# A change to a kernel

A Trainium2 kernel in Tile. Each change is traced through the code before it is run; then its result is given, and at the end why.

## The kernel

This version passes the check below.

~~~python
from contextlib import ExitStack
import concourse.bass as bass
import concourse.tile as tile
from concourse import mybir
from concourse.masks import make_identity, make_upper_triangular
from concourse._compat import with_exitstack
FP = mybir.dt.float32
I32 = mybir.dt.int32
AF = mybir.ActivationFunctionType
ALU = mybir.AluOpType
AX = mybir.AxisListType
@with_exitstack
def kernel_body(
    ctx: ExitStack,
    tc: tile.TileContext,
    x: bass.AP,
    w_qkva: bass.AP,
    gamma: bass.AP,
    router_w: bass.AP,
    w0: bass.AP,
    w1: bass.AP,
    wo: bass.AP,
    out: bass.AP,
):
    nc = tc.nc
    P = 128
    B, N, D = x.shape
    NE, _, H = w0.shape
    KC = D // P
    G, S = B, N
    CAP = (int(2.0 * S / NE) + 3) // 4 * 4
    NH = CAP // P
    U = 512
    UT = U // P
    UPG = S // U
    TPG = S // P
    NC_H = -(-H // P)
    HS = [min(P, H - c * P) for c in range(NC_H)]
    HF = H // P
    EPS = 1e-5
    GB = 2
    NB = G // GB
    T = GB * TPG
    UB = GB * UPG
    NS = -(-NC_H // 2)
    SW = [min(2 * P, H - s * 2 * P) for s in range(NS)]
    const = ctx.enter_context(tc.tile_pool(name="const", bufs=1))
    wpool = ctx.enter_context(tc.tile_pool(name="weights", bufs=8))
    pa = ctx.enter_context(tc.tile_pool(name="tokens", bufs=1))
    pg = ctx.enter_context(tc.tile_pool(name="gate", bufs=1))
    route = ctx.enter_context(tc.tile_pool(name="route", bufs=2))
    pb = ctx.enter_context(tc.tile_pool(name="experts", bufs=2))
    dram = ctx.enter_context(tc.tile_pool(name="dram", bufs=1, space=bass.MemoryType.DRAM))
    psum = ctx.enter_context(tc.tile_pool(name="psum", bufs=1, space=bass.MemoryType.PSUM))
    def ps_h(name):
        return psum.tile([P, 512], FP, tag="ps_h", name=name, bufs=4)
    def ps_y(name):
        return psum.tile([P, 512], FP, tag="ps_y", name=name, bufs=2)
    def ps_a(name):
        return psum.tile([P, 512], FP, tag="ps_a", name=name, bufs=2)
    gam = const.tile([P, KC], FP, tag="gam", name="gam")
    nc.scalar.dma_start(gam, gamma.rearrange("(c p) -> p c", p=P))
    wr = const.tile([P, KC, NE], FP, tag="wr", name="wr")
    nc.scalar.dma_start(wr, router_w.rearrange("(c p) e -> p c e", p=P))
    wq_sb = pa.tile([P, 3 * KC, D], FP, tag="wq_sb", name="wq_sb")
    nc.scalar.dma_start(wq_sb, w_qkva.rearrange("(c p) d -> p c d", p=P))
    def load_x(u):
        b, hf = divmod(u, UPG)
        t = pa.tile([P, UT, D], FP, tag="xt", name=f"xt{u}", bufs=4)
        nc.sync.dma_start(t, x[b, hf * U : (hf + 1) * U, :].rearrange("(i p) d -> p i d", p=P))
        return t
    def load_w(b, e, s):
        lo, w = s * 2 * P, SW[s]
        a = wpool.tile([P, 2, KC, 2 * P], FP, tag="w01", name=f"w01_{b}_{e}_{s}")
        nc.sync.dma_start(a[:, 0, :, :w], w0[e, :, lo : lo + w].rearrange("(k p) h -> p k h", p=P))
        nc.sync.dma_start(a[:, 1, :, :w], w1[e, :, lo : lo + w].rearrange("(k p) h -> p k h", p=P))
        return a
    def load_wo(b, e, s):
        lo, w = s * 2 * P, SW[s]
        o = wpool.tile([P, 2, D], FP, tag="wo", name=f"wo_{b}_{e}_{s}")
        if w == 2 * P:
            nc.sync.dma_start(o, wo[e, lo : lo + w, :].rearrange("(c p) d -> p c d", p=P))
        else:
            nc.sync.dma_start(o[:w, 0, :], wo[e, lo : lo + w, :])
        return o
    def load_expert(b, e):
        return [load_w(b, e, s) for s in range(NS)], [load_wo(b, e, s) for s in range(NS)]
    xts = {u: load_x(u) for u in range(3)}
    ident = const.tile([P, P], FP, tag="ident", name="ident")
    make_identity(nc, ident)
    before = const.tile([P, P], FP, tag="before", name="before")
    make_upper_triangular(nc, before, val=1.0, diag=False)
    ones = const.tile([P, P], FP, tag="ones", name="ones")
    nc.gpsimd.memset(ones, 1.0)
    slots = const.tile([P, CAP], FP, tag="slots", name="slots")
    nc.gpsimd.iota(slots, pattern=[[1, CAP]], base=0, channel_multiplier=0,
                   allow_small_or_imprecise_dtypes=True)
    desc = const.tile([P, NE], FP, tag="desc", name="desc")
    nc.gpsimd.iota(desc, pattern=[[-1, NE]], base=NE, channel_multiplier=0,
                   allow_small_or_imprecise_dtypes=True)
    rows = const.tile([P, TPG], FP, tag="rows", name="rows")
    nc.gpsimd.iota(rows, pattern=[[P, TPG]], base=0, channel_multiplier=1,
                   allow_small_or_imprecise_dtypes=True)
    powers = const.tile([P, 2, UT], FP, tag="powers", name="powers")
    nc.gpsimd.memset(powers[:, 0, :], -0.5)
    nc.gpsimd.memset(powers[:, 1, :], 0.5)
    wT = const.tile([P, KC, 3 * D], FP, tag="wT", name="wT")
    for k in range(KC):
        for half in range(2):
            pw = ps_h(f"pw_{k}_{half}")
            for c in range(3):
                nc.tensor.transpose(
                    pw[:, c * P : (c + 1) * P],
                    wq_sb[:, half * 3 + c, k * P : (k + 1) * P],
                    ident,
                )
            nc.vector.tensor_scalar(
                wT[:, k, half * 3 * P : (half + 1) * 3 * P], pw[:, : 3 * P],
                gam[:, k : k + 1], None, ALU.mult,
            )
    xn_d = [dram.tile([S, D], FP, tag=f"xn{g}", name=f"xn{g}") for g in range(G)]
    y_d = [dram.tile([NE * CAP, D], FP, tag=f"y{g}", name=f"y{g}") for g in range(G)]
    x1_d = [dram.tile([U, D], FP, tag=f"x1{u}", name=f"x1{u}") for u in range(G * UPG)]
    logits, gates, yrow, tok = {}, {}, {}, {}
    def moments(src, nm):
        st = pa.tile([P, UT, 6], FP, tag="bst", name=f"bst_{nm}", bufs=2)
        mv = pa.tile([P, UT, 2], FP, tag="bmv", name=f"bmv_{nm}", bufs=2)
        for i in range(UT):
            nc.vector.bn_stats(st[:, i, :], src[:, i, :])
            nc.vector.bn_aggr(mv[:, i, :], st[:, i, :])
        rs = pa.tile([P, UT], FP, tag="brs", name=f"brs_{nm}", bufs=2)
        nc.gpsimd.tensor_scalar(rs, mv[:, :, 1], EPS, None, ALU.add)
        nc.gpsimd.tensor_tensor(rs, rs, powers[:, 0, :], ALU.pow)
        return mv, rs
    def scale_rows(dst, src, mv, rs):
        for i in range(UT):
            nc.vector.tensor_scalar(
                dst[:, i, :], src[:, i, :], mv[:, i, 0:1], rs[:, i : i + 1],
                ALU.subtract, ALU.mult,
            )
    def to_channels(dst, src, nm, ps):
        for k in range(KC):
            pt = ps(f"pt_{nm}_{k}")
            for i in range(UT):
                nc.tensor.transpose(
                    pt[:, i * P : (i + 1) * P], src[:, i, k * P : (k + 1) * P], ident
                )
            nc.scalar.copy(dst[:, k, :], pt)
    carry = {}
    def unit_steps(u, ps_1, ps_2):
        b, hf = divmod(u, UPG)
        t = {}
        def norms():
            if u not in xts:
                xts[u] = load_x(u)
            xt = xts[u]
            mv, rs = moments(xt, f"a{u}")
            rn = pa.tile([P, UT], FP, tag="rn", name=f"rn_{u}", bufs=2)
            nc.gpsimd.tensor_tensor(rn, mv[:, :, 1], powers[:, 1, :], ALU.pow)
            nc.gpsimd.tensor_tensor(rn, rn, rs, ALU.mult)
            nc.gpsimd.tensor_scalar(rn, rn, float(D) ** 0.5, 1e-12, ALU.mult, ALU.max)
            nc.vector.reciprocal(rn, rn)
            nc.vector.scalar_tensor_tensor(rs, rs, float(D) ** 0.5, rn, ALU.mult, ALU.mult)
            h = pa.tile([P, UT, D], FP, tag="h", name=f"h_{u}", bufs=2)
            scale_rows(h, xt, mv, rs)
            t["h"] = h
        def h_channels():
            t["hT"] = pa.tile([P, KC, U], FP, tag="hT", name=f"hT_{u}", bufs=2)
            to_channels(t["hT"], t["h"], f"h{u}", ps_1)
            t["oT"] = pa.tile([P, KC, U], FP, tag="oT", name=f"oT_{u}")
        def project(c, nm):
            pp = ps_2(f"p{nm}_{u}_{c}")
            for k in range(KC):
                nc.tensor.matmul(
                    pp, lhsT=wT[:, k, c * P : (c + 1) * P], rhs=t["hT"][:, k, :],
                    start=(k == 0), stop=(k == KC - 1),
                )
            return pp
        def gate_a(c):
            ap = project(2 * KC + c, "a")
            t["at", c] = pa.tile([P, U], FP, tag="at", name=f"at_{u}_{c}", bufs=2)
            nc.scalar.activation(t["at", c], ap, AF.Sigmoid)
        def scan(c):
            kvp = project(KC + c, "kv")
            y = pa.tile([P, U], FP, tag=f"y{c}", name=f"y_{u}_{c}", bufs=2)
            first = 0.0 if hf == 0 else carry[c][:, U - 1 : U]
            nc.vector.tensor_tensor_scan(y, t["at", c], kvp, first, ALU.mult, ALU.add)
            carry[c] = y
        def mix(c):
            qp = project(c, "q")
            nc.vector.tensor_tensor(t["oT"][:, c, :], qp, carry[c], ALU.mult)
        def to_tokens(j):
            po = ps_1(f"po_{u}_{j}")
            for i in range(2):
                for c in range(KC):
                    nc.tensor.transpose(
                        po[:, i * D + c * P : i * D + (c + 1) * P],
                        t["oT"][:, c, (2 * j + i) * P : (2 * j + i + 1) * P],
                        ident,
                    )
            xs = xts[u][:, 2 * j : 2 * j + 2, :].rearrange("p i d -> p (i d)")
            nc.vector.tensor_tensor(xs, po, xs, ALU.add)
        def second_norm():
            xt = xts.pop(u)
            nc.sync.dma_start(x1_d[u].rearrange("(i p) d -> p i d", p=P), xt)
            mv, rs = moments(xt, f"f{u}")
            xn = pa.tile([P, UT, D], FP, tag="xn", name=f"xn_{u}", bufs=2)
            scale_rows(xn, xt, mv, rs)
            nc.sync.dma_start(
                xn_d[b][hf * U : (hf + 1) * U, :].rearrange("(i p) d -> p i d", p=P), xn
            )
            t["xn"] = xn
        def x_channels():
            t["xnT"] = pa.tile([P, KC, U], FP, tag="xnT", name=f"xnT_{u}")
            to_channels(t["xnT"], t["xn"], f"x{u}", ps_1)
        def router():
            blk, ub = divmod(u, UB)
            if ub == 0:
                logits[blk] = route.tile([P, T, NE], FP, tag="logits", name=f"logits{blk}", bufs=1)
            pl = ps_1(f"pl_{u}")
            for i in range(UT):
                for k in range(KC):
                    nc.tensor.matmul(
                        pl[:, i * NE : (i + 1) * NE],
                        lhsT=t["xnT"][:, k, i * P : (i + 1) * P], rhs=wr[:, k, :],
                        start=(k == 0), stop=(k == KC - 1),
                    )
            nc.scalar.copy(
                logits[blk][:, ub * UT : (ub + 1) * UT, :].rearrange("p i e -> p (i e)"),
                pl[:, : UT * NE],
            )
        first = [norms, h_channels]
        mixer = [f for c in range(KC) for f in (
            lambda c=c: gate_a(c), lambda c=c: scan(c), lambda c=c: mix(c))]
        mixer += [lambda: to_tokens(0), lambda: to_tokens(1)]
        return first, mixer, [second_norm, x_channels, router]
    def gate_steps(n):
        V = nc.vector
        tt = V.tensor_tensor
        v = {}
        def over_e(a):
            return a.unsqueeze(2).to_broadcast([P, T, NE])
        def ten(tag, shape):
            v[tag] = pg.tile(shape, FP, tag=tag, name=f"{tag}_{n}")
            return v[tag]
        def softmax():
            gates[n] = route.tile([P, 2, T], FP, tag="gates", name=f"gates{n}", bufs=2)
            yrow[n] = route.tile([P, 2, T], I32, tag="yrow", name=f"yrow{n}", bufs=2)
            tok[n] = route.tile([P, GB, NH, NE], I32, tag="tok", name=f"tok{n}", bufs=2)
            L = logits[n]
            raw = ten("raw", [P, T, NE])
            red = ten("red", [P, T])
            V.tensor_reduce(red, L, AX.X, ALU.max)
            tt(raw, L, over_e(red), ALU.subtract)
            nc.scalar.activation(raw, raw, AF.Exp)
            V.tensor_reduce(red, raw, AX.X, ALU.add)
            V.reciprocal(red, red)
            tt(raw, raw, over_e(red), ALU.mult)
        def top2():
            raw = v["raw"]
            gt = ten("gt", [P, 2, T])
            ms = ten("ms", [P, 2, T])
            m = ten("m", [P, 2, T, NE])
            sc = ten("sc", [P, T, NE])
            for r in range(2):
                V.tensor_reduce(gt[:, r, :], raw, AX.X, ALU.max)
                tt(sc, raw, over_e(gt[:, r, :]), ALU.is_equal)
                tt(sc, sc, desc.unsqueeze(1).to_broadcast([P, T, NE]), ALU.mult)
                V.tensor_reduce(ms[:, r, :], sc, AX.X, ALU.max)
                tt(m[:, r], sc, over_e(ms[:, r, :]), ALU.is_equal)
                if r == 0:
                    V.tensor_scalar(sc, m[:, 0], -1.0, 1.0, ALU.mult, ALU.add)
                    tt(raw, raw, sc, ALU.mult)
        def counts():
            m = v["m"]
            mg = m.rearrange("p r (g j) e -> p r g j e", g=GB)
            mc = ten("mc", [P, 2, GB, TPG + 1, NE])
            V.memset(mc[:, :, :, 0, :], 0.0)
            for j in range(TPG):
                tt(mc[:, :, :, j + 1, :], mc[:, :, :, j, :], mg[:, :, :, j, :], ALU.add)
            pos_ps = ps_a(f"pos_{n}")[:, : 2 * T * NE]
            v["pos_ps"] = pos_ps
            nc.tensor.matmul(pos_ps, lhsT=before, rhs=m.rearrange("p r t e -> p (r t e)"),
                             start=True, stop=False)
            nc.tensor.matmul(pos_ps, lhsT=ones, rhs=mc[:, :, :, :TPG, :], start=False, stop=True)
            cnt_ps = ps_a(f"cnt_{n}")
            nc.tensor.matmul(cnt_ps[:, : GB * NE], lhsT=ones, rhs=mc[:, 0, :, TPG, :],
                             start=True, stop=True)
            cnt = ten("cnt", [P, GB, NE])
            V.tensor_scalar(cnt.rearrange("p g e -> p (g e)"), cnt_ps[:, : GB * NE],
                            float(CAP), None, ALU.min)
        def places():
            m, cnt, gt, ms = v["m"], v["cnt"], v["gt"], v["ms"]
            pm = ten("pm", [P, 2, T, NE])
            pv = v["pos_ps"].rearrange("p (r t e) -> p r t e", r=2, e=NE)
            tt(pm[:, 0], pv[:, 0], m[:, 0], ALU.mult)
            tt(
                pm[:, 1].rearrange("p (g j) e -> p g j e", g=GB),
                pv[:, 1].rearrange("p (g j) e -> p g j e", g=GB),
                cnt.unsqueeze(2).to_broadcast([P, GB, TPG, NE]),
                ALU.add,
            )
            tt(pm[:, 1], pm[:, 1], m[:, 1], ALU.mult)
            pos = ten("pos", [P, 2, T])
            V.tensor_reduce(pos, pm, AX.X, ALU.add)
            keep = ten("keep", [P, 2, T])
            V.tensor_scalar(keep, pos, float(CAP), None, ALU.is_lt)
            tt(pos, pos, keep, ALU.mult)
            tt(gates[n], gt, keep, ALU.mult)
            V.tensor_scalar(ms, ms, float(-CAP), float(NE * CAP), ALU.mult, ALU.add)
            tt(yrow[n], ms, pos, ALU.add)
            for r in range(2):
                tt(
                    keep[:, r].rearrange("p (g j) -> p g j", g=GB),
                    keep[:, r].rearrange("p (g j) -> p g j", g=GB),
                    rows.unsqueeze(1).to_broadcast([P, GB, TPG]),
                    ALU.mult,
                )
                tt(pm[:, r], m[:, r], over_e(keep[:, r, :]), ALU.mult)
        def tokens(gl, part):
            pm, pos = v["pm"], v["pos"]
            if part == 0:
                v["ptok"] = ps_a(f"ptok_{n}_{gl}")
            ptok = v["ptok"]
            for q in range(part * 4, part * 4 + 4):
                r, j = divmod(q, TPG)
                t = gl * TPG + j
                at = pg.tile([P, CAP], FP, tag="oneh", name=f"oneh_{n}_{gl}_{q}", bufs=4)
                V.tensor_scalar(at, slots, pos[:, r, t : t + 1], None, ALU.is_equal)
                nc.tensor.matmul(
                    ptok[:NE, :CAP], lhsT=pm[:, r, t, :], rhs=at,
                    start=(q == 0), stop=(q == 2 * TPG - 1),
                )
            if part < 3:
                return
            te = pg.tile([NE, CAP], FP, tag="te", name=f"te_{n}_{gl}", bufs=2)
            nc.scalar.copy(te, ptok[:NE, :CAP])
            pk = ps_a(f"pk_{n}_{gl}")
            for hh in range(NH):
                nc.tensor.transpose(
                    pk[:, hh * NE : (hh + 1) * NE], te[:, hh * P : (hh + 1) * P], ident[:NE, :NE]
                )
            V.tensor_copy(tok[n][:, gl].rearrange("p h e -> p (h e)"), pk[:, : NH * NE])
        steps = [softmax, top2, counts, places]
        return steps + [lambda gl=gl, q=q: tokens(gl, q) for gl in range(GB) for q in range(4)]
    def combine_steps(n):
        steps = []
        xs = {}
        def tile_of(u, i):
            b, hf = divmod(u, UPG)
            if i == 0:
                xs[u] = pb.tile([P, UT, D], FP, tag="xc", name=f"xc{u}", bufs=2)
                nc.sync.dma_start(xs[u], x1_d[u].rearrange("(i p) d -> p i d", p=P))
            t = (u - n * UB) * UT + i
            for r in range(2):
                yg = pb.tile([P, D], FP, tag="yg", name=f"yg_{u}_{i}_{r}", bufs=6)
                nc.gpsimd.indirect_dma_start(
                    out=yg, out_offset=None, in_=y_d[b][:, :],
                    in_offset=bass.IndirectOffsetOnAxis(ap=yrow[n][:, r, t : t + 1], axis=0),
                )
                nc.vector.scalar_tensor_tensor(
                    xs[u][:, i, :], yg, gates[n][:, r, t : t + 1], xs[u][:, i, :],
                    ALU.mult, ALU.add,
                )
            if i == UT - 1:
                nc.sync.dma_start(
                    out[b, hf * U : (hf + 1) * U, :].rearrange("(i p) d -> p i d", p=P), xs[u]
                )
        for u in range(n * UB, (n + 1) * UB):
            steps += [lambda u=u, i=i: tile_of(u, i) for i in range(UT)]
        return steps
    def gather_unit(n, e):
        xs = []
        for q in range(GB * NH):
            gl, hh = divmod(q, NH)
            xg = pb.tile([P, D], FP, tag="xg", name=f"xg_{n}_{e}_{q}", bufs=8)
            nc.gpsimd.indirect_dma_start(
                out=xg, out_offset=None, in_=xn_d[n * GB + gl][:, :],
                in_offset=bass.IndirectOffsetOnAxis(ap=tok[n][:, gl, hh, e : e + 1], axis=0),
            )
            xs.append(xg)
        return xs
    def run_block(n, aside):
        calls, total = [0], len(aside)
        n_calls = NE * (NS + 2) - 8
        def pump():
            calls[0] += 1
            due = -(-total * calls[0] // n_calls)
            while aside and total - len(aside) < due:
                aside.pop(0)()
        for e in range(NE):
            ws, wos = weights.pop((n, e))
            xs = ahead.pop((n, e))
            xT = pb.tile([P, KC, U], FP, tag="xT", name=f"xT_{n}_{e}")
            for k in range(KC):
                pt = ps_y(f"px_{n}_{e}_{k}")
                for q in range(UT):
                    nc.tensor.transpose(
                        pt[:, q * P : (q + 1) * P], xs[q][:, k * P : (k + 1) * P], ident
                    )
                nc.vector.tensor_copy(xT[:, k, :], pt)
            if e + 1 < NE:
                ahead[n, e + 1] = gather_unit(n, e + 1)
                weights[n, e + 1] = load_expert(n, e + 1)
            elif n + 1 < NB:
                weights[n + 1, 0] = load_expert(n + 1, 0)
            hid = []
            for c in range(NC_H):
                hs, s, i = HS[c], c // 2, c % 2
                hp = []
                for r in range(2):
                    pp = ps_h(f"ph_{n}_{e}_{c}_{r}")
                    for k in range(KC):
                        nc.tensor.matmul(
                            pp[:hs, :], lhsT=ws[s][:, r, k, i * P : i * P + hs], rhs=xT[:, k, :],
                            start=(k == 0), stop=(k == KC - 1),
                        )
                    hp.append(pp)
                gl = pb.tile([P, U], FP, tag="gl", name=f"gl_{n}_{e}_{c}")
                nc.scalar.activation(gl[:hs, :], hp[0][:hs, :], AF.Gelu_apprx_tanh)
                ht = pb.tile([P, U], FP, tag="hid", name=f"hid_{n}_{e}_{c}", bufs=14)
                nc.vector.tensor_tensor(ht[:hs, :], hp[1][:hs, :], gl[:hs, :], ALU.mult)
                hid.append(ht)
                if c % 2 == 0:
                    pump()
            for gl in range(GB):
                g = n * GB + gl
                po = ps_y(f"py_{n}_{e}_{gl}")
                for hh in range(NH):
                    q = gl * NH + hh
                    for c in range(NC_H):
                        hs = HS[c]
                        nc.tensor.matmul(
                            po[:, hh * D : (hh + 1) * D],
                            lhsT=hid[c][:hs, q * P : (q + 1) * P], rhs=wos[c // 2][:hs, c % 2, :],
                            start=(c == 0), stop=(c == NC_H - 1),
                        )
                ot = pb.tile([P, NH, D], FP, tag="ot", name=f"ot_{n}_{e}_{gl}")
                nc.scalar.copy(ot.rearrange("p h d -> p (h d)"), po)
                nc.sync.dma_start(
                    y_d[g][e * CAP : (e + 1) * CAP, :].rearrange("(h p) d -> p h d", p=P), ot
                )
                pump()
        while aside:
            aside.pop(0)()
    def block_steps(n, ps_1, ps_2):
        parts = [unit_steps(u, ps_1, ps_2) for u in range(n * UB, (n + 1) * UB)]
        steps = list(parts[0][0])
        for i, (_, mixer, tail) in enumerate(parts):
            ahead_ = list(parts[i + 1][0]) if i + 1 < len(parts) else []
            steps += mixer[:3] + ahead_[:1] + mixer[3:] + ahead_[1:] + tail
        return steps + gate_steps(n)
    for f in block_steps(0, ps_y, ps_h):
        f()
    weights = {(0, 0): load_expert(0, 0)}
    ahead = {(0, 0): gather_unit(0, 0)}
    for n in range(NB):
        aside, late = [], []
        if n + 1 < NB:
            aside = block_steps(n + 1, ps_a, ps_a)
            aside.append(lambda n=n: ahead.update({(n + 1, 0): gather_unit(n + 1, 0)}))
        if n > 0:
            late = combine_steps(n - 1)
        order = [((i + 0.5) / len(a), i, f) for a in (aside, late) for i, f in enumerate(a)]
        run_block(n, [f for _, _, f in sorted(order, key=lambda x: x[0])])
    for f in combine_steps(NB - 1):
        f()
_INS = ['L0_attn_x', 'L0_attn_w_qkva', 'L0_attn_gamma', 'L0_ffn_router_w',
        'L0_ffn_w0_kernel', 'L0_ffn_w1_kernel', 'L0_ffn_wo_kernel']
_OUTS = [((8, 1024, 256), 'float32')]
def kernel(**inputs):
    import numpy as _np
    import concourse.bacc as _bacc
    import concourse.tile as _tile
    from concourse import mybir as _mybir
    from concourse.bass_utils import run_bass_kernel_spmd as _run
    nc = _bacc.Bacc("TRN2", target_bir_lowering=False, num_devices=1)
    arrays, args = {}, []
    for name in _INS:
        a = _np.ascontiguousarray(inputs[name])
        arrays[f"in_{name}_dram"] = a
        args.append(nc.dram_tensor(f"in_{name}_dram", a.shape, _mybir.dt.from_np(a.dtype), kind="ExternalInput").ap())
    for i, (shape, dtype) in enumerate(_OUTS):
        dt = _mybir.dt.from_np(_np.dtype(dtype))
        args.append(nc.dram_tensor(f"out_{i}_dram", shape, dt, kind="ExternalOutput").ap())
    with _tile.TileContext(nc) as tc:
        kernel_body(tc, *args)
    r = _run(nc, [arrays], core_ids=[0])
    got = tuple(r.results[0][f"out_{i}_dram"] for i in range(len(_OUTS)))
    return got[0]
~~~

## The check

Each version is built for the chip and then run in the instruction-level simulator with its race detector on. The run must end, and the outputs must be finite and agree with the reference within bounds. A version can fail by a data race, a semaphore race, a deadlock, NaN or inf, wrong values, a read of memory that it has not written, or a refusal by the build. The simulator fills memory that was never written with NaN and refuses most reads of bytes that still belong to an earlier tile. Tile gives a tile its slot at its first write; tiles of one tag take their slots in the order in which the code first writes them, while other ready work may be reordered; a deadlock over slots is found when the kernel is built.

## Change 1, to the kernel above

~~~diff
--- before.py
+++ after.py
@@ -52,12 +52,15 @@
     pb = ctx.enter_context(tc.tile_pool(name="experts", bufs=2))
     dram = ctx.enter_context(tc.tile_pool(name="dram", bufs=1, space=bass.MemoryType.DRAM))
     psum = ctx.enter_context(tc.tile_pool(name="psum", bufs=1, space=bass.MemoryType.PSUM))
-    def ps_h(name):
-        return psum.tile([P, 512], FP, tag="ps_h", name=name, bufs=4)
-    def ps_y(name):
-        return psum.tile([P, 512], FP, tag="ps_y", name=name, bufs=2)
+    BANKS = {"z": 2, "pa": 1, "pb": 1, "py": 2, "aside": 2}
+    def bank(tag, name):
+        return psum.tile([P, 512], FP, tag=tag, name=name, bufs=BANKS[tag])
     def ps_a(name):
-        return psum.tile([P, 512], FP, tag="ps_a", name=name, bufs=2)
+        return bank("aside", name)
+    turn = [0]
+    def ps_first(name):
+        turn[0] += 1
+        return bank(("z", "py", "pa", "z", "py", "pb")[turn[0] % 6], name)
     gam = const.tile([P, KC], FP, tag="gam", name="gam")
     nc.scalar.dma_start(gam, gamma.rearrange("(c p) -> p c", p=P))
     wr = const.tile([P, KC, NE], FP, tag="wr", name="wr")
@@ -66,7 +69,7 @@
     nc.scalar.dma_start(wq_sb, w_qkva.rearrange("(c p) d -> p c d", p=P))
     def load_x(u):
         b, hf = divmod(u, UPG)
-        t = pa.tile([P, UT, D], FP, tag="xt", name=f"xt{u}", bufs=4)
+        t = pa.tile([P, UT, D], FP, tag="xt", name=f"xt{u}", bufs=3)
         nc.sync.dma_start(t, x[b, hf * U : (hf + 1) * U, :].rearrange("(i p) d -> p i d", p=P))
         return t
     def load_w(b, e, s):
@@ -83,8 +86,6 @@
         else:
             nc.sync.dma_start(o[:w, 0, :], wo[e, lo : lo + w, :])
         return o
-    def load_expert(b, e):
-        return [load_w(b, e, s) for s in range(NS)], [load_wo(b, e, s) for s in range(NS)]
     xts = {u: load_x(u) for u in range(3)}
     ident = const.tile([P, P], FP, tag="ident", name="ident")
     make_identity(nc, ident)
@@ -107,7 +108,7 @@
     wT = const.tile([P, KC, 3 * D], FP, tag="wT", name="wT")
     for k in range(KC):
         for half in range(2):
-            pw = ps_h(f"pw_{k}_{half}")
+            pw = ps_first(f"pw_{k}_{half}")
             for c in range(3):
                 nc.tensor.transpose(
                     pw[:, c * P : (c + 1) * P],
@@ -138,38 +139,39 @@
                 dst[:, i, :], src[:, i, :], mv[:, i, 0:1], rs[:, i : i + 1],
                 ALU.subtract, ALU.mult,
             )
-    def to_channels(dst, src, nm, ps):
-        for k in range(KC):
-            pt = ps(f"pt_{nm}_{k}")
-            for i in range(UT):
-                nc.tensor.transpose(
-                    pt[:, i * P : (i + 1) * P], src[:, i, k * P : (k + 1) * P], ident
-                )
-            nc.scalar.copy(dst[:, k, :], pt)
+    def to_channels(dst, src, k, nm, ps):
+        pt = ps(f"pt_{nm}_{k}")
+        for i in range(UT):
+            nc.tensor.transpose(
+                pt[:, i * P : (i + 1) * P], src[:, i, k * P : (k + 1) * P], ident
+            )
+        nc.scalar.copy(dst[:, k, :], pt)
     carry = {}
-    def unit_steps(u, ps_1, ps_2):
+    def unit_steps(u, ps):
         b, hf = divmod(u, UPG)
         t = {}
-        def norms():
-            if u not in xts:
-                xts[u] = load_x(u)
-            xt = xts[u]
-            mv, rs = moments(xt, f"a{u}")
+        def first_moments():
+            for later in (u, u + 1):
+                if later < G * UPG and later not in xts:
+                    xts[later] = load_x(later)
+            t["mv"], t["rs"] = moments(xts[u], f"a{u}")
             rn = pa.tile([P, UT], FP, tag="rn", name=f"rn_{u}", bufs=2)
-            nc.gpsimd.tensor_tensor(rn, mv[:, :, 1], powers[:, 1, :], ALU.pow)
-            nc.gpsimd.tensor_tensor(rn, rn, rs, ALU.mult)
+            nc.gpsimd.tensor_tensor(rn, t["mv"][:, :, 1], powers[:, 1, :], ALU.pow)
+            nc.gpsimd.tensor_tensor(rn, rn, t["rs"], ALU.mult)
             nc.gpsimd.tensor_scalar(rn, rn, float(D) ** 0.5, 1e-12, ALU.mult, ALU.max)
+            t["rn"] = rn
+        def first_norm():
+            rn, rs = t["rn"], t["rs"]
             nc.vector.reciprocal(rn, rn)
             nc.vector.scalar_tensor_tensor(rs, rs, float(D) ** 0.5, rn, ALU.mult, ALU.mult)
-            h = pa.tile([P, UT, D], FP, tag="h", name=f"h_{u}", bufs=2)
-            scale_rows(h, xt, mv, rs)
-            t["h"] = h
-        def h_channels():
-            t["hT"] = pa.tile([P, KC, U], FP, tag="hT", name=f"hT_{u}", bufs=2)
-            to_channels(t["hT"], t["h"], f"h{u}", ps_1)
-            t["oT"] = pa.tile([P, KC, U], FP, tag="oT", name=f"oT_{u}")
+            t["h"] = pa.tile([P, UT, D], FP, tag="h", name=f"h_{u}")
+            scale_rows(t["h"], xts[u], t["mv"], rs)
+        def h_channels(k):
+            if k == 0:
+                t["hT"] = pa.tile([P, KC, U], FP, tag="hT", name=f"hT_{u}", bufs=2)
+            to_channels(t["hT"], t["h"], k, f"h{u}", ps)
         def project(c, nm):
-            pp = ps_2(f"p{nm}_{u}_{c}")
+            pp = ps(f"p{nm}_{u}_{c}")
             for k in range(KC):
                 nc.tensor.matmul(
                     pp, lhsT=wT[:, k, c * P : (c + 1) * P], rhs=t["hT"][:, k, :],
@@ -178,8 +180,10 @@
             return pp
         def gate_a(c):
             ap = project(2 * KC + c, "a")
-            t["at", c] = pa.tile([P, U], FP, tag="at", name=f"at_{u}_{c}", bufs=2)
-            nc.scalar.activation(t["at", c], ap, AF.Sigmoid)
+            at = pa.tile([P, U], FP, tag="at", name=f"at_{u}_{c}", bufs=2)
+            nc.scalar.activation(at, ap, AF.Tanh, scale=0.5)
+            nc.gpsimd.tensor_scalar(at, at, 0.5, 0.5, ALU.mult, ALU.add)
+            t["at", c] = at
         def scan(c):
             kvp = project(KC + c, "kv")
             y = pa.tile([P, U], FP, tag=f"y{c}", name=f"y_{u}_{c}", bufs=2)
@@ -187,10 +191,12 @@
             nc.vector.tensor_tensor_scan(y, t["at", c], kvp, first, ALU.mult, ALU.add)
             carry[c] = y
         def mix(c):
+            if c == 0:
+                t["oT"] = pa.tile([P, KC, U], FP, tag="oT", name=f"oT_{u}")
             qp = project(c, "q")
             nc.vector.tensor_tensor(t["oT"][:, c, :], qp, carry[c], ALU.mult)
         def to_tokens(j):
-            po = ps_1(f"po_{u}_{j}")
+            po = ps(f"po_{u}_{j}")
             for i in range(2):
                 for c in range(KC):
                     nc.tensor.transpose(
@@ -200,24 +206,25 @@
                     )
             xs = xts[u][:, 2 * j : 2 * j + 2, :].rearrange("p i d -> p (i d)")
             nc.vector.tensor_tensor(xs, po, xs, ALU.add)
+        def second_moments():
+            nc.sync.dma_start(x1_d[u].rearrange("(i p) d -> p i d", p=P), xts[u])
+            t["mv"], t["rs"] = moments(xts[u], f"f{u}")
         def second_norm():
-            xt = xts.pop(u)
-            nc.sync.dma_start(x1_d[u].rearrange("(i p) d -> p i d", p=P), xt)
-            mv, rs = moments(xt, f"f{u}")
             xn = pa.tile([P, UT, D], FP, tag="xn", name=f"xn_{u}", bufs=2)
-            scale_rows(xn, xt, mv, rs)
+            scale_rows(xn, xts.pop(u), t["mv"], t["rs"])
             nc.sync.dma_start(
                 xn_d[b][hf * U : (hf + 1) * U, :].rearrange("(i p) d -> p i d", p=P), xn
             )
             t["xn"] = xn
-        def x_channels():
-            t["xnT"] = pa.tile([P, KC, U], FP, tag="xnT", name=f"xnT_{u}")
-            to_channels(t["xnT"], t["xn"], f"x{u}", ps_1)
+        def x_channels(k):
+            if k == 0:
+                t["xnT"] = pa.tile([P, KC, U], FP, tag="xnT", name=f"xnT_{u}")
+            to_channels(t["xnT"], t["xn"], k, f"x{u}", ps)
         def router():
             blk, ub = divmod(u, UB)
             if ub == 0:
                 logits[blk] = route.tile([P, T, NE], FP, tag="logits", name=f"logits{blk}", bufs=1)
-            pl = ps_1(f"pl_{u}")
+            pl = ps(f"pl_{u}")
             for i in range(UT):
                 for k in range(KC):
                     nc.tensor.matmul(
@@ -229,11 +236,13 @@
                 logits[blk][:, ub * UT : (ub + 1) * UT, :].rearrange("p i e -> p (i e)"),
                 pl[:, : UT * NE],
             )
-        first = [norms, h_channels]
+        def each(f):
+            return [lambda c=c: f(c) for c in range(KC)]
+        first = [first_moments, first_norm] + each(h_channels)
         mixer = [f for c in range(KC) for f in (
             lambda c=c: gate_a(c), lambda c=c: scan(c), lambda c=c: mix(c))]
-        mixer += [lambda: to_tokens(0), lambda: to_tokens(1)]
-        return first, mixer, [second_norm, x_channels, router]
+        mixer += each(to_tokens)
+        return first, mixer, [second_moments, second_norm] + each(x_channels) + [router]
     def gate_steps(n):
         V = nc.vector
         tt = V.tensor_tensor
@@ -344,31 +353,39 @@
         steps = [softmax, top2, counts, places]
         return steps + [lambda gl=gl, q=q: tokens(gl, q) for gl in range(GB) for q in range(4)]
     def combine_steps(n):
-        steps = []
-        xs = {}
-        def tile_of(u, i):
+        xs, rows_of = {}, {}
+        def fetch(u, i):
             b, hf = divmod(u, UPG)
             if i == 0:
                 xs[u] = pb.tile([P, UT, D], FP, tag="xc", name=f"xc{u}", bufs=2)
                 nc.sync.dma_start(xs[u], x1_d[u].rearrange("(i p) d -> p i d", p=P))
             t = (u - n * UB) * UT + i
+            rows_of[u, i] = []
             for r in range(2):
                 yg = pb.tile([P, D], FP, tag="yg", name=f"yg_{u}_{i}_{r}", bufs=6)
                 nc.gpsimd.indirect_dma_start(
                     out=yg, out_offset=None, in_=y_d[b][:, :],
                     in_offset=bass.IndirectOffsetOnAxis(ap=yrow[n][:, r, t : t + 1], axis=0),
                 )
+                rows_of[u, i].append(yg)
+        def add(u, i):
+            b, hf = divmod(u, UPG)
+            t = (u - n * UB) * UT + i
+            for r, yg in enumerate(rows_of.pop((u, i))):
                 nc.vector.scalar_tensor_tensor(
                     xs[u][:, i, :], yg, gates[n][:, r, t : t + 1], xs[u][:, i, :],
                     ALU.mult, ALU.add,
                 )
             if i == UT - 1:
                 nc.sync.dma_start(
-                    out[b, hf * U : (hf + 1) * U, :].rearrange("(i p) d -> p i d", p=P), xs[u]
-                )
-        for u in range(n * UB, (n + 1) * UB):
-            steps += [lambda u=u, i=i: tile_of(u, i) for i in range(UT)]
-        return steps
+                    out[b, hf * U : (hf + 1) * U, :].rearrange("(i p) d -> p i d", p=P),
+                    xs.pop(u),
+                )
+        return [(lambda u=u, i=i: fetch(u, i), lambda u=u, i=i: add(u, i))
+                for u in range(n * UB, (n + 1) * UB) for i in range(UT)]
+    units = [(n, e) for n in range(NB) for e in range(NE)]
+    sets = [(n, e, s) for n, e in units for s in range(NS)]
+    w01, wos, sums, inputs, cols = {}, {}, {}, {}, {}
     def gather_unit(n, e):
         xs = []
         for q in range(GB * NH):
@@ -379,92 +396,201 @@
                 in_offset=bass.IndirectOffsetOnAxis(ap=tok[n][:, gl, hh, e : e + 1], axis=0),
             )
             xs.append(xg)
-        return xs
-    def run_block(n, aside):
-        calls, total = [0], len(aside)
-        n_calls = NE * (NS + 2) - 8
-        def pump():
-            calls[0] += 1
-            due = -(-total * calls[0] // n_calls)
-            while aside and total - len(aside) < due:
-                aside.pop(0)()
-        for e in range(NE):
-            ws, wos = weights.pop((n, e))
-            xs = ahead.pop((n, e))
-            xT = pb.tile([P, KC, U], FP, tag="xT", name=f"xT_{n}_{e}")
-            for k in range(KC):
-                pt = ps_y(f"px_{n}_{e}_{k}")
-                for q in range(UT):
-                    nc.tensor.transpose(
-                        pt[:, q * P : (q + 1) * P], xs[q][:, k * P : (k + 1) * P], ident
-                    )
-                nc.vector.tensor_copy(xT[:, k, :], pt)
-            if e + 1 < NE:
-                ahead[n, e + 1] = gather_unit(n, e + 1)
-                weights[n, e + 1] = load_expert(n, e + 1)
-            elif n + 1 < NB:
-                weights[n + 1, 0] = load_expert(n + 1, 0)
-            hid = []
-            for c in range(NC_H):
-                hs, s, i = HS[c], c // 2, c % 2
-                hp = []
-                for r in range(2):
-                    pp = ps_h(f"ph_{n}_{e}_{c}_{r}")
-                    for k in range(KC):
-                        nc.tensor.matmul(
-                            pp[:hs, :], lhsT=ws[s][:, r, k, i * P : i * P + hs], rhs=xT[:, k, :],
-                            start=(k == 0), stop=(k == KC - 1),
-                        )
-                    hp.append(pp)
-                gl = pb.tile([P, U], FP, tag="gl", name=f"gl_{n}_{e}_{c}")
-                nc.scalar.activation(gl[:hs, :], hp[0][:hs, :], AF.Gelu_apprx_tanh)
-                ht = pb.tile([P, U], FP, tag="hid", name=f"hid_{n}_{e}_{c}", bufs=14)
-                nc.vector.tensor_tensor(ht[:hs, :], hp[1][:hs, :], gl[:hs, :], ALU.mult)
-                hid.append(ht)
-                if c % 2 == 0:
-                    pump()
-            for gl in range(GB):
-                g = n * GB + gl
-                po = ps_y(f"py_{n}_{e}_{gl}")
-                for hh in range(NH):
-                    q = gl * NH + hh
-                    for c in range(NC_H):
-                        hs = HS[c]
-                        nc.tensor.matmul(
-                            po[:, hh * D : (hh + 1) * D],
-                            lhsT=hid[c][:hs, q * P : (q + 1) * P], rhs=wos[c // 2][:hs, c % 2, :],
-                            start=(c == 0), stop=(c == NC_H - 1),
-                        )
-                ot = pb.tile([P, NH, D], FP, tag="ot", name=f"ot_{n}_{e}_{gl}")
-                nc.scalar.copy(ot.rearrange("p h d -> p (h d)"), po)
-                nc.sync.dma_start(
-                    y_d[g][e * CAP : (e + 1) * CAP, :].rearrange("(h p) d -> p h d", p=P), ot
-                )
-                pump()
-        while aside:
-            aside.pop(0)()
-    def block_steps(n, ps_1, ps_2):
-        parts = [unit_steps(u, ps_1, ps_2) for u in range(n * UB, (n + 1) * UB)]
+        inputs[n, e] = xs
+    def input_channels(n, e, k):
+        if k == 0:
+            cols[n, e] = pb.tile([P, KC, GB, CAP], FP, tag="xT", name=f"xT_{n}_{e}")
+        pt = ps_a(f"px_{n}_{e}_{k}")
+        for q in range(UT):
+            nc.tensor.transpose(
+                pt[:, q * P : (q + 1) * P], inputs[n, e][q][:, k * P : (k + 1) * P], ident
+            )
+        nc.vector.tensor_copy(cols[n, e][:, k, :, :].rearrange("p g s -> p (g s)"), pt)
+    def column_sums(n, e):
+        xT = cols[n, e]
+        b11, b12, b21, b22 = xT[:, 0, 0], xT[:, 0, 1], xT[:, 1, 0], xT[:, 1, 1]
+        tb = pb.tile([P, 4, CAP], FP, tag="tb", name=f"tb_{n}_{e}")
+        t1, t2, t3, t4 = (tb[:, i, :] for i in range(4))
+        V = nc.vector
+        V.tensor_tensor(t1, b12, b11, ALU.subtract)
+        V.tensor_tensor(t2, b22, t1, ALU.subtract)
+        V.tensor_tensor(t3, b22, b12, ALU.subtract)
+        V.tensor_tensor(t4, b21, t2, ALU.subtract)
+        cols[n, e] = b11, b21, b22, t1, t2, t3, t4
+    def row_sums(j):
+        n, e, s = sets[j]
+        w = SW[s]
+        (a11, a12), (a21, a22) = [[w01[j][:, r, k, :w] for k in range(KC)] for r in range(2)]
+        sb = pb.tile([P, 4, 2 * P], FP, tag="sb", name=f"sb_{n}_{e}_{s}")
+        s1, s2, s3, s4 = (sb[:, i, :w] for i in range(4))
+        nc.gpsimd.tensor_tensor(s1, a21, a22, ALU.add)
+        nc.gpsimd.tensor_tensor(s2, s1, a11, ALU.subtract)
+        nc.gpsimd.tensor_tensor(s3, a11, a21, ALU.subtract)
+        nc.gpsimd.tensor_tensor(s4, a12, s2, ALU.subtract)
+        sums[j] = a11, a12, a22, s1, s2, s3, s4
+    class Set:
+        def __init__(self, j):
+            self.j = j
+            self.n, self.e, self.s = sets[j]
+            self.nq = min(2, NC_H - 2 * self.s)
+            self.hs = HS[2 * self.s]
+            self.wide = slice(0, self.nq * CAP)
+            self.a = sums.pop(j)
+            self.b = cols[self.n, self.e]
+        def mm(self, ps, a, b, first):
+            hs = self.hs
+            for i in range(self.nq):
+                nc.tensor.matmul(
+                    ps[:hs, i * CAP : (i + 1) * CAP], lhsT=a[:, i * hs : (i + 1) * hs], rhs=b,
+                    start=first and i == 0, stop=True, skip_group_check=True,
+                )
+        def ten(self, tag, nm, bufs):
+            t = pb.tile([P, 2 * CAP], FP, tag=tag, name=f"{nm}_{self.n}_{self.e}_{self.s}", bufs=bufs)
+            return t[: self.hs, self.wide]
+        def cut(self, ps):
+            return ps[: self.hs, self.wide]
+    ys = {}
+    def outputs(st, part):
+        gl, hh = divmod(part, 2)
+        n, e, s, hs = st.n, st.e, st.s, st.hs
+        if part % 2 == 0 and s == 0:
+            ys[n, e, gl] = bank("py", f"py_{n}_{e}_{gl}")
+        po = ys[n, e, gl]
+        for i in range(st.nq):
+            nc.tensor.matmul(
+                po[:, hh * D : (hh + 1) * D],
+                lhsT=st.hid[:hs, gl, i, hh * P : (hh + 1) * P], rhs=wos[st.j][:hs, i, :],
+                start=(s == 0 and hh == 0 and i == 0), stop=True, skip_group_check=True,
+            )
+        if part % 2 == 1 and s == NS - 1:
+            g = n * GB + gl
+            ot = pb.tile([P, NH, D], FP, tag="ot", name=f"ot_{n}_{e}_{gl}")
+            nc.scalar.copy(ot.rearrange("p h d -> p (h d)"), ys.pop((n, e, gl)))
+            nc.sync.dma_start(
+                y_d[g][e * CAP : (e + 1) * CAP, :].rearrange("(h p) d -> p h d", p=P), ot
+            )
+    def first_gate(st):
+        V = nc.vector
+        cg = st.ten("cg", "c12", 4)
+        V.tensor_tensor(cg, st.snap1, st.cut(st.pb), ALU.add)
+        nc.scalar.activation(cg, cg, AF.Gelu_apprx_tanh)
+        return cg
+    def second_gate(st, cg):
+        V = nc.vector
+        h22 = st.h2[: st.hs, 1, st.wide]
+        V.tensor_tensor(h22, h22, cg, ALU.mult)
+    def run_set(j, last, pump):
+        V, A = nc.vector, nc.scalar
+        st = Set(j)
+        a11, a12, a22, s1, s2, s3, s4 = st.a
+        b11, b21, b22, t1, t2, t3, t4 = st.b
+        nm = f"{st.n}_{st.e}_{st.s}"
+        z, p_a = bank("z", f"z_{nm}"), bank("pa", f"pa_{nm}")
+        st.hid = pb.tile([P, GB, 2, CAP], FP, tag="hid", name=f"hid_{nm}", bufs=3)
+        st.h2 = st.hid.rearrange("p g c s -> p g (c s)")
+        zz = st.cut(z)
+        st.mm(z, a11, b11, True)
+        snap0 = st.ten("snap", "sn0", 5)
+        A.copy(snap0, zz)
+        if last:
+            cg = first_gate(last)
+        st.mm(p_a, a12, b21, True)
+        c11 = st.ten("cg", "c11", 4)
+        V.tensor_tensor(c11, snap0, st.cut(p_a), ALU.add)
+        if last:
+            second_gate(last, cg)
+        A.activation(c11, c11, AF.Gelu_apprx_tanh)
+        if last:
+            outputs(last, 0)
+        st.mm(z, s2, t2, False)
+        st.snap1 = st.ten("snap", "sn1", 5)
+        A.copy(st.snap1, zz)
+        p_b = st.pb = bank("pb", f"pb_{nm}")
+        st.mm(p_b, s1, t1, True)
+        if last:
+            outputs(last, 1)
+        st.mm(z, s3, t3, False)
+        snap2 = st.ten("snap", "sn2", 5)
+        A.copy(snap2, zz)
+        V.tensor_tensor(st.h2[: st.hs, 1, st.wide], snap2, st.cut(p_b), ALU.add)
+        pump()
+        if last:
+            outputs(last, 2)
+            outputs(last, 3)
+        st.mm(z, a22, t4, False)
+        V.tensor_tensor(st.h2[: st.hs, 0, st.wide], zz, c11, ALU.mult)
+        st.mm(p_b, s4, b22, False)
+        pump()
+        return st
+    def block_steps(n, ps):
+        parts = [unit_steps(u, ps) for u in range(n * UB, (n + 1) * UB)]
         steps = list(parts[0][0])
         for i, (_, mixer, tail) in enumerate(parts):
-            ahead_ = list(parts[i + 1][0]) if i + 1 < len(parts) else []
-            steps += mixer[:3] + ahead_[:1] + mixer[3:] + ahead_[1:] + tail
+            nxt = list(parts[i + 1][0]) if i + 1 < len(parts) else []
+            steps += mixer[:3] + nxt[:2] + mixer[3:] + nxt[2:] + tail
         return steps + gate_steps(n)
-    for f in block_steps(0, ps_y, ps_h):
+    AHEAD = 6
+    def load_set(j):
+        if j < len(sets):
+            w01[j] = load_w(*sets[j])
+    def load_out(j):
+        if j < len(sets):
+            wos[j] = load_wo(*sets[j])
+    for f in block_steps(0, ps_first):
         f()
-    weights = {(0, 0): load_expert(0, 0)}
-    ahead = {(0, 0): gather_unit(0, 0)}
-    for n in range(NB):
-        aside, late = [], []
-        if n + 1 < NB:
-            aside = block_steps(n + 1, ps_a, ps_a)
-            aside.append(lambda n=n: ahead.update({(n + 1, 0): gather_unit(n + 1, 0)}))
-        if n > 0:
-            late = combine_steps(n - 1)
-        order = [((i + 0.5) / len(a), i, f) for a in (aside, late) for i, f in enumerate(a)]
-        run_block(n, [f for _, _, f in sorted(order, key=lambda x: x[0])])
-    for f in combine_steps(NB - 1):
-        f()
+    for j in range(AHEAD):
+        load_set(j)
+        load_out(j)
+    gather_unit(0, 0)
+    for k in range(KC):
+        input_channels(0, 0, k)
+    column_sums(0, 0)
+    row_sums(0)
+    PUMPS = 2 * NE * NS
+    with tc.manual_schedule():
+        last = None
+        for n in range(NB):
+            plan = {}
+            if n + 1 < NB:
+                steps = block_steps(n + 1, ps_a)
+                for i, f in enumerate(steps):
+                    plan.setdefault(i * (PUMPS - 8) // len(steps), []).append(f)
+                plan.setdefault(PUMPS - 7, []).append(lambda n=n: gather_unit(n + 1, 0))
+            if n > 0:
+                for i, (fetch, add) in enumerate(combine_steps(n - 1)):
+                    plan.setdefault(6 + 5 * i, []).append(fetch)
+                    plan.setdefault(8 + 5 * i, []).append(add)
+            at = [0]
+            def pump():
+                for f in plan.pop(at[0], []):
+                    f()
+                j, half = at[0] // 2 + n * NE * NS, at[0] % 2
+                e, s = at[0] // (2 * NS), j % NS
+                nxt = (n, e + 1) if e + 1 < NE else (n + 1, 0)
+                if nxt in units:
+                    if half == 0 and s == 0 and e + 1 < NE:
+                        gather_unit(*nxt)
+                    if half == 1 and s == 3:
+                        input_channels(*nxt, 0)
+                    if half == 0 and s == 4:
+                        input_channels(*nxt, 1)
+                    if half == 1 and s == 4:
+                        column_sums(*nxt)
+                at[0] += 1
+            for j in range(n * NE * NS, (n + 1) * NE * NS):
+                if j + 1 < len(sets):
+                    row_sums(j + 1)
+                st = run_set(j, last, pump)
+                load_set(j + AHEAD)
+                load_out(j + AHEAD)
+                last = st
+        cg = first_gate(last)
+        second_gate(last, cg)
+        for part in range(4):
+            outputs(last, part)
+    for fetch, add in combine_steps(NB - 1):
+        fetch()
+        add()
 _INS = ['L0_attn_x', 'L0_attn_w_qkva', 'L0_attn_gamma', 'L0_ffn_router_w',
         'L0_ffn_w0_kernel', 'L0_ffn_w1_kernel', 'L0_ffn_wo_kernel']
 _OUTS = [((8, 1024, 256), 'float32')]
~~~

### Trace

1. The hunks, in the order of the diff.
- PSUM: `BANKS = {"z": 2, "pa": 1, "pb": 1, "py": 2, "aside": 2}` replaces three tags. `ps_first` rotates over z, py, pa and pb.
- `xt` goes to 3 buffers and `load_expert` is removed. `pw` now uses `ps_first`.
- `to_channels` handles one `k` per call. Unit steps are split finer, `h` has 1 buffer, and Sigmoid becomes Tanh plus a GpSimd affine.
- Combine splits into `fetch` and `add`.
- The expert becomes seven products over `sb`, `tb`, `snap`, `cg` and `hid`, on banks z, pa, pb and py.
- The driver is a `plan` by pump number inside `with tc.manual_schedule():`. The `gates` and `yrow` lines are untouched (`bufs=2`).

2. Sizes. x is 8 x 1024 x 256, so KC=2, U=512, TPG=8, GB=2, NB=4, UB=4, T=16. Unit inputs fill `xT` only if GB*CAP=512, so CAP=256 and NE=8. H is not printed. The pump needs `s == 4`, so NS is at least 5. The last `add` sits at 8+75=83, so `PUMPS`=16*NS must exceed 83, and NS is at least 6. A stride of 5 is also the widest that fits 96 pumps (6*15+8=98 would not). NS=6 and PUMPS=96 are taken as a likely inference.

3. PSUM space: 2+1+1+2+2 = 8 banks of 2 KiB, exactly the eight banks. Each tile is 512 fp32, one bank.

4. SBUF bytes per partition, small tiles rounded up to 32.
- const: 8896.
- weights: 8*4096 + 8*2048 = 49152.
- tokens: wq 6144, xt 12288, statistics 384, h 4096, hT 8192, oT 4096, at 4096, y0 and y1 8192, xn 8192, xnT 4096 = 59776.
- gate: 11008. route: 1280.
- experts: xc 8192, yg 6144, xg 8192, xT 8192, tb 8192, sb 8192, snap 10240, cg 8192, hid 12288, ot 4096 = 81920.

The total is 212032. The Trainium skill's SBUF page gives about 208 KiB usable, so it fits with about 800 bytes to spare.

5. Is the algebra right? With P1=a11b11, P2=a12b21, P5=s1t1, P6=s2t2, P7=s3t3, P3=s4b22:
- `c11` = P1+P2 = C11.
- `snap1` = P1+P6.
- `snap2` = that + P7, and adding `p_b`=P5 gives C22.
- t4 = b21-t2, so z + a22*t4 = C21.
- `first_gate` adds `snap1` to P5+P3, which is C12.

The products C21*gelu(C11) and C22*gelu(C12) are the right pairs. Tanh: 0.5*tanh(x/2)+0.5 is the sigmoid.

6. Written bits. `start=first and i == 0` clears the bank over the written quadrants. The i=1 half then finds clear bits and overwrites, as the Trainium skill's PSUM page states. The later `False` products find set bits and add. The py bank starts only at s=0, hh=0, i=0, and hh=1 overwrites. Each VectorE operation of the set that reads a bank has one PSUM operand (`snap1` with `st.cut(st.pb)`, `zz` with `c11`). GpSimd's `row_sums` and affine touch SBUF only.

7. Slots inside the set loop, read in code order.
- z, pa: last reads are in the same `run_set`.
- pb: set j is last read by `first_gate(last)` in run_set j+1, before `p_b = st.pb = bank(...)` is written.
- hid: two live of 3. snap: `snap1` plus three, of 5. sb: j and j+1 of 2.
- w01: j+1..j+6, six of 8. wo: j..j+6, seven of 8.
- py: each pair is copied out by `outputs` before the next pair's first write.

All close.

8. Slots of the unit steps. `xt` has 3: `first_moments(2)` loads xt3 after `second_norm(0)` popped xt0, and `first_moments(3)` loads xt4 after unit 1's tail. `h` has 1: `first_norm(u+1)` follows `h_channels(u)`. aside has 2: `ptok` or `pos_ps` holds one over several pumps while `px`, `cnt` or `pk` passes through the other. That closes given allocation from a free pool.

9. Order of reads and gathers. `gather_unit(n+1, 0)` is at pump 89, after the last token step (79*88//80=86). `input_channels(n+1,0)` is at pump 91 and 92. `fetch` of block n-1 begins at pump 6, past the last set's outputs, which run around pumps 0 and 1. All sources are written earlier in code order.

10. Slots of `gates` and `yrow`, two each. Who holds them during block n=1? `gates[0]` is read by `combine_steps(0)`, placed by `plan.setdefault(8 + 5 * i, []).append(add)`: i=14 at pump 78, i=15 at pump 83. `gates[1]` was written during block 0 and is needed by the combine of block 1. `gates[2]` is made by `gate_steps(2)`, in the same pumps.

When is `gates[2]` first written? A unit gives 4+8+5=17 steps, four units 68, and the gate 12, so 80 in all. softmax is index 68 and places is 71: 71*88//80 = 78. There `tt(gates[n], gt, keep, ALU.mult)` writes `gates[2]`, and `tt(yrow[n], ms, pos, ALU.add)` writes `yrow[2]`.

At pump 78 both `gates` slots are occupied. The release of `gates[0]` needs the `add` at pump 83, and `yrow[0]` is read by the `fetch` at pump 81.

11. Does reordering rescue it? Without the manual context, the scheduler could hold `places` back and run the later combines. That is why the earlier interleaving could pass: there `places` sat at 55.5/65=0.85 and the last combine at 15.5/16=0.97, the same overlap. Now the code runs under `with tc.manual_schedule():`, whose body is not printed. Read by its name, it keeps the written order. Then VectorE's write of `gates[2]` waits for a slot released only by `scalar_tensor_tensor(... gates[n][:, r, t : t + 1] ...)`, behind it on VectorE's own in-order queue. The Trainium skill describes VectorE's queue as strict FIFO, so the wait never ends.

The `yrow` write also precedes the `fetch` that must free its slot. That fetch feeds an `add` on VectorE but is itself on GpSimd. The `gates` cycle alone is closed.

Block 0 is free of this, since no combine runs there (`if n > 0`). The first meeting is n=1.

12. Other tags under the same test. `tok[n+1]` replaces `tok[n-1]`, whose last gather was in block n-1. `logits` has 1 buffer, rewritten by the next block's router after softmax read it. yg holds at most two pairs of 6, and xc two of 2 with the older one stored at its last `add`. These close.

13. Weighing. Space, PSUM bits, algebra and the per-set slots hold. The one fault is the third `gates` tile, first written at pump 78 while the slot's old tile is read until pump 83, in a region that keeps code order. It rests on NS=6 (with NS=7 `places` falls at 71*104//80=92 and is clear) and on the meaning of the manual context. The forecast is a slot deadlock in block 1, found when the kernel is built.

Verdict before the run: it deadlocks (chance of passing: 14 in 100).

### Result

The version deadlocked.

~~~text
DeadlockException: Deadlock detected!
Tile gates2_7036 (needed by I-7200, InstTensorTensor from kernel.py::318) is waiting for a slot of tag 'gates' of pool 'route' (bufs=2); all of that tag's slots are held by gates0_661, gates1_3518.
Tile sb_1_7_0_7337 (needed by I-7338, InstTensorTensor from kernel.py::426) is waiting for a slot of tag 'sb' of pool 'experts' (bufs=2); all of that tag's slots are held by sb_1_6_4_7154, sb_1_6_5_7243.
If the tiles on a line above must be live at the same time, raise bufs= for their tag or give some of them another tag.
  line 612, in kernel: with _tile.TileContext(nc) as tc:
~~~

## Trying a fix

Step 10 found it: the first line is `gates2`, refused while `gates0` and `gates1` hold both slots, as `places` at pump 78 precedes the `add` at 83. The second line, `sb_1_7_0`, likely follows from stalled VectorE. Restriding also frees `yrow`, without SBUF.

~~~diff
--- before.py
+++ after.py
@@ -559,6 +559,6 @@
             if n > 0:
                 for i, (fetch, add) in enumerate(combine_steps(n - 1)):
-                    plan.setdefault(6 + 5 * i, []).append(fetch)
-                    plan.setdefault(8 + 5 * i, []).append(add)
+                    plan.setdefault(6 + 4 * i, []).append(fetch)
+                    plan.setdefault(8 + 4 * i, []).append(add)
             at = [0]
             def pump():
~~~

The last `fetch` moves to pump 6+60=66 and the last `add` to 68, both before `places` at 78, so `gates0` and `yrow0` can be released first. Fetch still leads `add` by two pumps, so `yg` holds one pair at a time and `xc` still closes. No memory is added. The `sb` line should go with the first. The remaining risk is a later fault that the deadlock hid, such as wrong values or a race. Chance of passing: 82 in 100.

The patched version passed the check.

The patched version passed, so the stride of 4 closes the deadlock, and the `sb` line went without an edit to that tag. It was not run on a chip. The patch cures the fault for the check and gives up the combine's spread over pumps 69 to 83. Another place would be a third buffer for `gates` and `yrow`, 256 bytes together.

## Why change 1 failed

By the rule the check gives, a tile takes its slot at its first write. When written order is kept, the last read of the tile it replaces must therefore not stand behind that write on the same in-order engine, nor wait for work that does. A read on another engine may come later in the code if nothing that it needs, and nothing ahead of it on its own engine, waits for the write. The kernel before the change had the same overlap and the same two buffers each for `gates` and `yrow`; Tile's freedom to reorder ready work likely protected it. That `tc.manual_schedule()` removes this freedom is read from its name and the result.

On a chip. The build stops while the instructions are being ordered, so no program exists and nothing reaches a chip.

The trace in hindsight. Steps 10 and 11 decided it and hold: 17 steps a unit, 80 in all and 88 usable pumps recount. The SBUF total of 212032 bytes in step 4 recounts too.

Step 2 inferred NS=6 because H is not printed; the tile names `sb_1_6_5` and `sb_1_7_0` settle it. Step 11 guessed from its name that `tc.manual_schedule()` keeps written order; the failing run and the pass of the patched version agree with that. Whether `yrow` alone would block is not settled: the message lists no `yrow` tile, and the patched version moves both its reads and those of `gates`. The trace did not foresee the `sb` line.

To carry over. When a kernel's order becomes manual, compare, for each tag with rotating slots, the emission point of the new tile's first write with that of the last read of the tile it replaces, above all when both are on one in-order engine. Work interleaved by two separate pump formulas needs both evaluated in real numbers.
